# A change to a kernel

A Trainium2 kernel in raw Bass. Each change is traced through the code before it is run; then its result is given, and at the end why.

## The inputs

From the reference program:

~~~python
kernel_name = 'mk_flamingo_gated_d2_seqx_r8_f9cc7d'
~~~

The reference program's inputs, by name, type and shape:

~~~text
x: float32 [16, 64, 128]
ctx_1024: float32 [16, 64, 128]
fside_1xSxS2_0: float32 [1, 64, 64]
mask_BxS2_bk0: bool [16, 64]
g_xattn: float32 [2]
g_ffn: float32 [2]
L0_xattn_Wq: float32 [128, 128]
L0_xattn_bq: float32 [128]
L0_xattn_Wk: float32 [128, 128]
L0_xattn_bk: float32 [128]
L0_xattn_Wv: float32 [128, 128]
L0_xattn_bv: float32 [128]
L0_xattn_Wo: float32 [128, 128]
L0_xattn_bo: float32 [128]
L0_ffn_gate_w: float32 [8, 128]
L0_ffn_shared_gate: float32 [256, 128]
L0_ffn_shared_up: float32 [256, 128]
L0_ffn_shared_down: float32 [128, 256]
L0_ffn_r_gate: float32 [8, 256, 128]
L0_ffn_r_up: float32 [8, 256, 128]
L0_ffn_r_down: float32 [8, 128, 256]
L1_xattn_in_proj_w: float32 [384, 128]
L1_xattn_in_proj_b: float32 [384]
L1_xattn_out_proj_w: float32 [128, 128]
L1_xattn_out_proj_b: float32 [128]
L1_ffn_wi_w: float32 [512, 128]
L1_ffn_wo_w: float32 [128, 512]
L1_ffn_lora_As: float32 [8, 16, 128]
L1_ffn_lora_Bs: float32 [8, 512, 16]
L1_ffn_top_k_indices: int32 [2]
L1_ffn_top_k_values: float32 [2]
~~~

## The kernel

This version passes the check below. Parts that the changes do not touch are left out, as marked.

~~~python
from contextlib import ExitStack
import concourse.bass as bass
from concourse import mybir
F32 = mybir.dt.float32
BF16 = mybir.dt.bfloat16
U32 = mybir.dt.uint32
I32 = mybir.dt.int32
ALU = mybir.AluOpType
ACT = mybir.ActivationFunctionType
AX = mybir.AxisListType
B, S, D = 16, 64, 128
H, DK = 16, 8
T = B * S
P = 128
TILES = T // P
CH = 2
TPC = TILES // CH
TC = T // CH
PIECES = 4
TPP = TILES // PIECES
PAIRS = B // 2
UNITS = PAIRS * 2
HH = H // 2
HP = H // 2
HG = 4
E, F = 8, 256
SLOT_TILES = TILES + E - 1
ROW_TILES = E * TILES + SLOT_TILES - TILES
GROUPS = [(0, 4), (4, 6), (6, 8)]
ROW = D + 4
F1 = 512
FB1 = F1 // P
RANK, TOPK = 16, 2
SCALE = DK ** -0.5
EPS = 1e-5
NEG = -3.4028234663852886e38
WK, WV, BK, BV, BQ = 0, D, 2 * D, 2 * D + 1, 2 * D + 2
WQ, WO, WGATE = 2 * D + 3, 3 * D + 3, 4 * D + 3
ATT_COLS = 4 * D + 3 + E
ID, W8, THR, TRI8, JT = 0, 128, 136, 144, 208
HM = JT + 16
REG, JP = HM + HG, HM + HG + E
CONST_COLS = JP + 16
BO0, BO1, GATES, TOPV = 0, D, 2 * D, 2 * D + 4
ROW_COLS = 2 * D + 4 + TOPK
def last_bcast(ap, n):
    return bass.AP(ap.tensor, ap.offset, [list(d) for d in ap.ap] + [[0, n]])
def mid_bcast(ap, n):
    dims = [list(d) for d in ap.ap]
    return bass.AP(ap.tensor, ap.offset, dims[:1] + [[0, n]] + dims[1:])
def build(nc, x_in, ctx_in, att0, att1, consts, constb, rows, shared, rgu, rdn, ffn1, lora, topi,
          bias, mask, tok_ids, empty_in, out):
    with ExitStack() as ctx:
        def sb(name, shape, dt=F32):
            return ctx.enter_context(nc.sbuf_tensor(name, shape, dt))
        def sem(name):
            return ctx.enter_context(nc.semaphore(name))
        pair = [ctx.enter_context(nc.psum_tensor(f"pair{i}", [P, 1024], F32)) for i in range(2)]
        bank = [pair[i // 2][:, i % 2 * 512:(i % 2 + 1) * 512] for i in range(4)]
        bank += [ctx.enter_context(nc.psum_tensor(f"bank{i}", [P, 512], F32))[:, :] for i in range(4, 8)]
        heads = [pair[i][:, 256:768].rearrange("p (h k) -> p h k", h=HH) for i in range(2)]
        xs_dram = nc.dram_tensor("sorted_rows", [ROW_TILES * P, ROW], F32).ap()
        y_dram = nc.dram_tensor("routed_rows", [T, D], F32).ap()
# ... lines 64 to 76 left out
        bm = wsh[:, 0:PAIRS * S].rearrange("p (a k) -> p a k", a=PAIRS)
# ... lines 78 to 90 left out
        KT = sb("KT", [P, T])
        QT = sb("QT", [P, T])
# ... lines 93 to 96 left out
        Sa = sb("Sa", [P, 3, HH * S])
        Sx = sb("Sx", [P, 2, HH * S])
        Pe = sb("Pe", [P, 3, HH * S])
        mx = sb("mx", [P, 4, HH])
# ... lines 101 to 103 left out
        PT = big[:, :].rearrange("p (a t) -> p a t", a=HP)
        hsT = big[:, 0:2 * T].rearrange("p (f t) -> p f t", f=2)
        XS = big[:, 2 * T:2 * T + SLOT_TILES * ROW].rearrange("p (j c) -> p j c", c=ROW)
# ... lines 107 to 155 left out
        s_ve_, s_pow, s_nmr, s_xnv, s_xna, s_xT, s_xnT = map(
            sem, ("s_var", "s_pow", "s_nmr", "s_xnv", "s_xna", "s_xT", "s_xnT"))
        s_exp, s_T, s_pt, s_av, s_oT, s_op, s_res = map(
            sem, ("s_exp", "s_T", "s_pt", "s_av", "s_oT", "s_op", "s_res"))
        s_Se, s_So, s_ev, s_adde, s_addo, s_mxe, s_mxo, s_sube, s_subo = map(
            sem, ("s_Se", "s_So", "s_ev", "s_adde", "s_addo", "s_mxe", "s_mxo", "s_sube", "s_subo"))
# ... lines 162 to 171 left out
        XT_BANK = [(4, 5, 7, 7), (0, 1, 0, 1), (4, 5, 7, 7), (0, 4, 4, 4)]
        K_BANK, V_BANK = [(0, 2), (5, 0)], [(6, 7), (0, 1)]
        Q_BANK = XT_BANK[0::2]
        T_BANK, AV_BANK, OP_BANK = (4, 5), 6, 7
        SH_BANKS = [(3, 4), (6, 7), (3, 1), (6, 7)]
        SD_BANK = (4, 3)
        UP_BANKS = [(0, 1), (2, 3), (5, 6)]
        DN_BANK = (7, 4, 0, 1)
        LG_BANK = (2, 5, 2)
        ACT_HEADS = 2
        RES_X2, RES_L1 = PIECES, 2 * PIECES
        block = ctx.enter_context(nc.Block())
        def tiles(c):
            return slice(c * TPC, (c + 1) * TPC)
        def cols(c, n=TC):
            return slice(c * n, (c + 1) * n)
        def piece(a):
            return slice(a * TPP, (a + 1) * TPP)
        def stat_count(q, a):
            return PIECES * q + a + 1
        def norm_count(q, a):
            return PIECES * q + a + 1 - (2 if (q, a) >= (1, 2) else 0)
        def bank3(i, n):
            return bank[i][:, 0:n * (512 // n)].rearrange("p (a b) -> p a b", a=n)
        @block.sync
        def _(sp):
            for c in range(CH):
                sp.dma_start(ctxT[:, cols(c)], ctx_in[:, cols(c)]).then_inc(d_ctx[c], 16)
                sp.dma_start(xr[0][:, tiles(c), :], x_in.rearrange("(i p) d -> p i d", p=P)[:, tiles(c), :])\
# ... lines 201 to 220 left out
            sp.wait_ge(s_Se, PAIRS)
            sp.wait_ge(s_So, PAIRS)
            for k in range(TOPK):
                i = sp.value_load(tki[0:1, k:k + 1], min_val=0, max_val=E - 1)
# ... lines 225 to 227 left out
            def first_rows(j0, j1):
                return nc.values_load_multi_w_load_instructions(
                    row0[0:1, j0:j1], engines=[mybir.EngineType.SP], min_val=0, max_val=(ROW_TILES - 1) * P,
                    skip_runtime_bounds_check_because="the table clamps these values")[1]
# ... lines 232 to 251 left out
        def _(pool):
            links = [0]
            def link(ins):
                links[0] += 1
                ins.then_inc(g_chain, 1)
                pool.wait_ge(g_chain, links[0])
            pool.memset(nhalf[:, :], -0.5).then_inc(s_nh, 1)
            pool.wait_ge(s_nh, 1)
            def rstd_of(q, a):
                pool.wait_ge(s_ve_, stat_count(q, a))
                w = piece(a)
                pool.tensor_tensor(rstd[:, w], ve[:, w], nhalf[:, w], ALU.pow).then_inc(s_pow, 1)
            link(pool.memset(Vx[:, :, :, :], 0.0))
            for e in range(2):
                o = e * (DK + 1) + DK
                pool.memset(Vx[S * e:S * e + S, :, :, o:o + 1], 1.0).then_inc(s_zv, 1)
                pool.wait_ge(s_zv, e + 1)
            for a in (0, 1):
                rstd_of(0, a)
            def mask_keys(n, hs):
                w = (cols(1, TPP * P), cols(1))[n]
                pool.wait_ge(s_kt, n + 1)
                for h in hs:
                    m = cst[:, HM + h:HM + h + 1]
                    pool.tensor_tensor(Kx[:, h, w], KT[:, w],
                                       bass.AP(m.tensor, m.offset, [list(m.ap[0]), [0, w.stop - w.start]]), ALU.mult)\
                        .then_inc(s_kx1, 1)
            def add_bias(n):
                pool.wait_ge(s_ev, PAIRS + n + 1)
                sa = Sa[:, n % 2, :].rearrange("p (h k) -> p h k", h=HH)
                pool.tensor_tensor(sa, sa, mid_bcast(bm[:, n, :], HH), ALU.add).then_inc(s_addo, 1)
            def subtract(layer, n, hh):
                N = PAIRS * layer + n
                pool.wait_ge((s_mxe, s_mxo)[hh], (n, N)[hh] + 1)
                if N:
                    pool.wait_ge(s_exp, 2 * N - 1 + hh)
                pool.tensor_tensor(Sx[:, hh, :].rearrange("p (h k) -> p h k", h=HH),
                                   Sa[:, (2, n % 2)[hh], :].rearrange("p (h k) -> p h k", h=HH),
                                   last_bcast(mx[:, 2 * hh + n % 2, :], S), ALU.subtract)\
                    .then_inc((s_sube, s_subo)[hh], 1)
            def layer_norm(a):
                rstd_of(1, a)
                pool.wait_ge(s_pow, stat_count(1, a))
                for i in range(a * TPP, (a + 1) * TPP):
                    ins = pool.tensor_scalar(xn[:, i, :], xres[1][:, i, :], mv[:, i, 0:1], rstd[:, i:i + 1],
                                             ALU.subtract, ALU.mult)
                ins.then_inc(s_xnp, 1)
            pool.wait_ge(d_cst, 32)
            mask_keys(0, range(HG))
            mask_keys(1, range(1))
            rstd_of(0, 2)
            for n in range(PAIRS):
                if n == 7:
                    layer_norm(1)
                subtract(0, n, 1)
                if n == 0:
                    rstd_of(0, 3)
                    mask_keys(1, range(1, 2))
                if n == 1:
                    mask_keys(1, range(2, HG))
                if n == 5:
                    layer_norm(0)
            rstd_of(1, 2)
            def scatter(i):
                pool.indirect_dma_start(out=xs_dram, out_offset=bass.IndirectOffsetOnAxis(ap=slot[:, i:i + 1], axis=0),
                                        in_=xs[:, i, :], in_offset=None).then_inc(d_scat, 16)
            w = slice(*GROUPS[0])
            pool.wait_ge(s_score, 1)
            pool.tensor_tensor(xs[:, w, 0:D], xn[:, w, :], last_bcast(score[:, w], D), ALU.mult).then_inc(s_xs0, 1)
            pool.wait_ge(d_init, 16)
            pool.wait_ge(d_tok, 16)
            pool.wait_ge(s_xs0, 1)
            pool.wait_ge(s_slot, 1)
            for i in range(*GROUPS[0]):
                if i == 2:
                    rstd_of(1, 3)
                scatter(i)
            for g in range(1, len(GROUPS)):
                pool.wait_ge(s_slot, g + 1)
                pool.wait_ge(s_xs, g)
                for i in range(*GROUPS[g]):
                    scatter(i)
            for j in range(SLOT_TILES):
                pool.wait_ge(s_ys, j + 1)
                pool.indirect_dma_start(out=y_dram,
                                        out_offset=bass.IndirectOffsetOnAxis(ap=XS.bitcast(U32)[:, j, D:D + 1], axis=0),
                                        in_=ys[:, j, :], in_offset=None,
                                        bounds_check=T - 1, oob_is_err=False).then_inc(d_yscat, 16)
            for a in range(PIECES):
                rstd_of(2, a)
            add_bias(0)
            for n in range(PAIRS):
                if n in (5, 7):
                    rstd_of(3, (n - 5) // 2)
                subtract(1, n, 0)
                subtract(1, n, 1)
                if n < PAIRS - 1:
                    add_bias(n + 1)
            for a in (2, 3):
                rstd_of(3, a)
        @block.scalar
        def _(act):
            act.dma_start(wat[0][:, :], att0).then_inc(d_att0, 16)
            act.dma_start(cst[:, :], consts).then_inc(d_cst, 16)
            act.dma_start(cstb[:, :].bitcast(mybir.dt.uint16), constb).then_inc(d_cst, 16)
# ... lines 357 to 361 left out
                    act.wait_ge(s_kx0, HG - ACT_HEADS)
                    act.wait_ge(s_kx1, 2 * HG)
                act.activation(KT[:, cols(c)], bank[K_BANK[layer][c]][:, :], ACT.Identity,
                               bias=wat[layer][:, BK:BK + 1]).then_inc(s_kt, 1)
            def normalise(q, a):
                act.wait_ge(s_nmr, norm_count(q, a))
                for i in range(a * TPP + (q + 1) % 2, (a + 1) * TPP):
                    ins = act.activation(xn[:, i, :], xres[q][:, i, :], ACT.Identity,
                                         bias=nmr[:, i:i + 1], scale=rstd[:, i:i + 1])
                ins.then_inc(s_xna, 1)
            def xnT_evac(q, a):
                act.wait_ge(s_xT, PIECES * q + a + 1)
                act.activation(xnT[:, cols(a, TPP * P)], bank[XT_BANK[q][a]][:, 0:TPP * P], ACT.Copy).then_inc(s_xnT, 1)
            def xnT_evac_half(q):
                act.wait_ge(s_xT, PIECES * q + PIECES)
                act.activation(xnT[:, cols(1)], bank[XT_BANK[q][3]][:, :], ACT.Copy).then_inc(s_xnT, 2)
            def shared_tanh(n):
                act.wait_ge(s_shp, n + 1)
                if n >= 2:
                    act.wait_ge(s_shh, n - 1)
                act.activation(tnh[:, n % 2, :], bank[SH_BANKS[n][0]][:, :], ACT.Tanh, scale=0.5).then_inc(s_sht, 1)
            def v_evac(c, e):
                if e == 0:
                    act.wait_ge(s_zv, 2)
                    act.wait_ge(s_vp, c + 1)
                o = e * (DK + 1)
                src = bank[V_BANK[0][c]][S * e:S * e + S, :].rearrange("p (b a d) -> p b a d", b=HH, a=HP)
                ins = act.activation(Vx[S * e:S * e + S, c * HH:(c + 1) * HH, :, o:o + DK], src, ACT.Copy)
                if e == 1:
                    ins.then_inc(s_ve, 1)
            def oT_evac(layer, n):
                act.wait_ge(s_ot, PAIRS * layer + n + 1)
                act.activation(oT[:, cols(n, P)], bank[OP_BANK][:, 2 * P:3 * P], ACT.Identity,
                               bias=wat[layer][:, BV:BV + 1]).then_inc(s_oT, 1)
            def score_tanh(g):
                w = slice(*GROUPS[g])
                act.wait_ge(s_lmax, g + 1)
                act.activation(th[:, w], lmax[:, w], ACT.Tanh, scale=0.5).then_inc(s_th, 1)
            def relu1(s):
                act.wait_ge(s_z, s + 1)
                if s >= 2:
                    act.wait_ge(s_h1, s - 1)
                act.activation(r1[:, s % 2, :], bank[UP_BANKS[s % 3][1]][:, :], ACT.Relu).then_inc(s_r1, 1)
            def score_evac(layer, n):
                act.wait_ge(s_So, PAIRS * layer + n + 1)
                if n >= 2:
                    act.wait_ge(s_subo, PAIRS * layer + n - 1)
                act.activation(Sa[:, n % 2, :].rearrange("p (h k) -> p h k", h=HH), heads[1], ACT.Copy).then_inc(s_ev, 1)
            def exp(layer, n, hh):
                u, U = 2 * n + hh, UNITS * layer + 2 * n + hh
                act.wait_ge((s_sube, s_subo)[hh], PAIRS * layer + n + 1)
                if U >= 3:
                    act.wait_ge(s_T, U - 2)
                act.activation(Pe[:, u % 3, :], Sx[:, hh, :], ACT.Exp).then_inc(s_exp, 1)
            def pt_evac(layer, n, hh):
                act.wait_ge(s_T, UNITS * layer + 2 * n + hh + 1)
                act.activation(PT[:, 4 * hh:4 * hh + 4, cols(n, P)],
                               bank3(T_BANK[hh], 4), ACT.Copy).then_inc(s_pt, 1)
            def attention(layer):
                q = 2 * layer + 1
                score_evac(layer, 0)
                if layer == 0:
                    v_evac(0, 0)
                for n in range(PAIRS):
                    if n == 2:
                        xnT_evac_half(2 * layer)
                    if n >= 1:
                        exp(layer, n - 1, 1)
                    if n == 1 and layer == 0:
                        for e in range(2):
                            v_evac(1, e)
                    if layer == 0:
                        exp(0, n, 0)
                    if n == 0 and layer == 0:
                        v_evac(0, 1)
                    if n < PAIRS - 1:
                        score_evac(layer, n + 1)
                    if layer == 1:
                        exp(1, n, 0)
                    if n >= 1:
                        pt_evac(layer, n - 1, 1)
                    if n == 1:
                        normalise(2 * layer, 2)
                    pt_evac(layer, n, 0)
                    if n == 1:
                        normalise(2 * layer, 3)
                    if n >= 2:
                        oT_evac(layer, n - 2)
                    if n == 6 and layer == 1:
                        normalise(q, 0)
                    if n == 7:
                        xnT_evac(q, 0)
                        if layer == 0:
                            xnT_evac(q, 1)
                        else:
                            normalise(q, 1)
                exp(layer, PAIRS - 1, 1)
                pt_evac(layer, PAIRS - 1, 1)
                oT_evac(layer, 6)
                if layer == 0:
                    score_tanh(0)
                    normalise(q, 2)
                    xnT_evac(q, 2)
                    oT_evac(0, 7)
                    shared_tanh(0)
                    score_tanh(1)
                    normalise(q, 3)
                    shared_tanh(1)
                    xnT_evac(q, 3)
                    score_tanh(2)
# ... lines 472 to 525 left out
        def _(dve):
            links = [0]
            def link(ins):
                links[0] += 1
                ins.then_inc(v_chain, 1)
                dve.wait_ge(v_chain, links[0])
# ... lines 532 to 541 left out
            def mean_rstd(q, a):
                dve.wait_ge(s_pow, stat_count(q, a))
                w = piece(a)
                dve.scalar_tensor_tensor(out=nmr[:, w], in0=mv[:, w, 0], scalar=-1.0,
                                         in1=rstd[:, w], op0=ALU.mult, op1=ALU.mult).then_inc(s_nmr, 1)
            def normalise(q, a):
                mean_rstd(q, a)
                i = a * TPP
                dve.tensor_scalar(xn[:, i, :], xres[q][:, i, :], mv[:, i, 0:1], rstd[:, i:i + 1],
                                  ALU.subtract, ALU.mult).then_inc(s_xnv, 1)
            def v_evac(c):
                dve.wait_ge(s_vp, CH + c + 1)
                for e in range(2):
                    o = e * (DK + 1)
                    src = bank[V_BANK[1][c]][S * e:S * e + S, :].rearrange("p (b a d) -> p b a d", b=HH, a=HP)
                    ins = dve.tensor_copy(Vx[S * e:S * e + S, c * HH:(c + 1) * HH, :, o:o + DK], src)
                ins.then_inc(s_ve, 1)
            def q_evac(layer, a, n=1):
                dve.wait_ge(s_qp, PIECES * layer + a + n)
                dve.tensor_scalar(QT[:, a * TPP * P:(a + n) * TPP * P], bank[Q_BANK[layer][a]][:, 0:n * TPP * P],
                                  wat[layer][:, BQ:BQ + 1], SCALE, ALU.add, ALU.mult).then_inc(s_qt, n)
            def unit_e(layer, n):
                dve.wait_ge(s_Se, PAIRS * layer + n + 1)
                m = mx[:, n % 2, :]
                if layer == 0:
                    link(dve.tensor_reduce(m, heads[0], AX.X, ALU.max))
                    if n >= 1:
                        dve.wait_ge(s_exp, 2 * n - 1)
                    dve.tensor_tensor(Sx[:, 0, :].rearrange("p (h k) -> p h k", h=HH), heads[0],
                                      last_bcast(m, S), ALU.subtract).then_inc(s_sube, 1)
                else:
                    sa = Sa[:, 2, :].rearrange("p (h k) -> p h k", h=HH)
                    if n >= 1:
                        dve.wait_ge(s_sube, PAIRS + n)
                    dve.tensor_tensor(sa, heads[0], mid_bcast(bm[:, n, :], HH), ALU.add).then_inc(s_adde, 1)
                    dve.wait_ge(s_adde, n + 1)
                    dve.tensor_reduce(m, sa, AX.X, ALU.max).then_inc(s_mxe, 1)
            def max_o(layer, n):
                if layer == 0:
                    dve.wait_ge(s_ev, n + 1)
                else:
                    dve.wait_ge(s_addo, n + 1)
                dve.tensor_reduce(mx[:, 2 + n % 2, :], Sa[:, n % 2, :].rearrange("p (h k) -> p h k", h=HH),
                                  AX.X, ALU.max).then_inc(s_mxo, 1)
            def norm(layer, n):
                N = PAIRS * layer + n
                dve.wait_ge(s_av, N + 1)
                if N >= 2:
                    dve.wait_ge(s_ot, N - 1)
                av = bank[AV_BANK][:, 0:H * (DK + 1)].rearrange("p (h c) -> p h c", h=H)
                link(dve.reciprocal(rinv[:, n % 2, :], av[:, :, DK]))
                dve.tensor_tensor(On[:, n % 2, :].rearrange("p (h d) -> p h d", h=H), av[:, :, 0:DK],
                                  last_bcast(rinv[:, n % 2, :], DK), ALU.mult).then_inc(s_on, 1)
            def add_out(layer, a):
                dve.wait_ge(s_op, PAIRS * layer + TPP * (a + 1))
                dve.scalar_tensor_tensor(out=xres[2 * layer + 1][:, piece(a), :],
                                         in0=bank[OP_BANK][:, 0:TPP * D].rearrange("p (i d) -> p i d", i=TPP),
                                         scalar=tg[:, layer:layer + 1], in1=xres[2 * layer][:, piece(a), :],
                                         op0=ALU.mult, op1=ALU.add).then_inc(s_res, 1)
            def out_stats(layer, a):
                dve.wait_ge(s_res, (0, RES_L1)[layer] + a + 1)
                stats(2 * layer + 1, a)
            def pick(g):
                t0, t1 = GROUPS[g]
                w, n = slice(t0, t1), t1 - t0
                lg = bank[LG_BANK[g]][:, 0:n * E].rearrange("p (i e) -> p i e", e=E)
                dve.wait_ge(s_lg, g + 1)
                dve.tensor_reduce(lmax[:, w], lg, AX.X, ALU.max).then_inc(s_lmax, 1)
                dve.wait_ge(s_lmax, g + 1)
                link(dve.tensor_tensor(eq[:, w, :], lg, last_bcast(lmax[:, w], E), ALU.is_equal))
                link(dve.tensor_tensor(wv[:, w, :], eq[:, w, :], mid_bcast(cst[:, W8:W8 + E], n), ALU.mult))
                link(dve.tensor_reduce(fmx[:, w], wv[:, w, :], AX.X, ALU.max))
                dve.tensor_tensor(oh[:, w, :], wv[:, w, :], last_bcast(fmx[:, w], E), ALU.is_equal).then_inc(s_oh, 1)
                dve.wait_ge(s_th, g + 1)
                dve.tensor_scalar(score[:, w], th[:, w], 0.5, 0.5, ALU.mult, ALU.add).then_inc(s_score, 1)
# ... lines 617 to 620 left out
            def place(g):
                t0, t1 = GROUPS[g]
                w, n = slice(t0, t1), t1 - t0
                pre = bank[LG_BANK[g]][:, 64:64 + n * E].rearrange("p (i e) -> p i e", e=E)
                dve.wait_ge(s_pre, g + 1)
                link(dve.tensor_tensor(slo[:, w, :], pre, oh[:, w, :], ALU.mult))
                with nc.allow_low_precision(reason="one whole number and zeros"):
                    dve.tensor_reduce(slot[:, w], slo[:, w, :], AX.X, ALU.add).then_inc(s_slot, 1)
            def sum_groups(g):
                w = slice(0, GROUPS[g][0])
                dve.wait_ge(s_oh, g)
                with nc.allow_low_precision(reason="counts up to 8"):
                    dve.tensor_reduce(ohs[:, g, :], oh[:, w, :].rearrange("p i e -> p e i"), AX.X, ALU.add)\
                        .then_inc(s_ohs, 1)
            def tile_table():
# ... lines 636 to 645 left out
                link(dve.tensor_reduce(row0f[:, :], tbj[:, :, :], AX.X, ALU.add))
                dve.tensor_tensor(row0[:, :], row0f[:, :], cst[0:1, JP:JP + SLOT_TILES], ALU.add).then_inc(s_row, 1)
                link(dve.tensor_reduce(tef[:, :], tej[:, :, :], AX.X, ALU.add))
                dve.tensor_scalar(teo[:, :], tef[:, :], float(E - 1), float(2 * D), ALU.min, ALU.mult).then_inc(s_te, 1)
            def attention(layer, step):
                q = 2 * layer + 1
                for n in range(PAIRS):
                    unit_e(layer, n)
                    if n in (4, 6):
                        add_out(layer, n // 2 - 2)
                    if n in (6, 7) and layer == 1:
                        mean_rstd(q, n - 6)
                    if n == 2:
                        q_evac(layer, 2, 2)
                    if layer == 1:
                        max_o(layer, n)
                    if n >= 2:
                        norm(layer, n - 2)
                    if layer == 0:
                        max_o(layer, n)
                    if n == 0:
                        q_evac(layer, 1)
                        if layer == 0:
                            stats(0, 3)
                            dve.wait_ge(s_tg, 1)
                    if n == 1:
                        for a in (2, 3):
                            normalise(2 * layer, a)
                    if n in (4, 6):
                        out_stats(layer, n // 2 - 2)
                norm(layer, 6)
                add_out(layer, 2)
                out_stats(layer, 2)
                if layer == 0:
                    pick(0)
                    mean_rstd(q, 2)
                    norm(0, 7)
                    sum_groups(1)
                    place(0)
                    add_out(0, 3)
                    out_stats(0, 3)
                    pick(1)
                    sum_groups(2)
# ... lines 689 to 694 left out
                    scale_rows(2)
                    place(2)
                    tile_table()
                    step(2)
                    step(3)
                else:
                    norm(1, 7)
                    mean_rstd(q, 2)
                    step(0)
                    add_out(1, 3)
                    out_stats(1, 3)
                    mean_rstd(q, 3)
                    step(1)
# ... lines 708 to 715 left out
            def ffn1_step(s):
# ... lines 717 to 721 left out
                dve.scalar_tensor_tensor(out=h1T[:, f, cols(c)], in0=r1[:, s % 2, :], scalar=row[:, TOPV + 1:TOPV + 2],
                                         in1=r0[:, s % 2, :], op0=ALU.mult, op1=ALU.add).then_inc(s_h1, 1)
            dve.memset(zb[:, :], 0.0).then_inc(s_zb, 1)
            dve.wait_ge(d_x[0], 16)
# ... lines 726 to 795 left out
        def _(pe):
            def mm(o, l, r, first=True, last=True, **k):
                return pe.matmul(o, l, r, start=first, stop=last, **k)
            def keep_warm(b, n):
                for _ in range(n):
                    mm(bank[b][0:32, :].rearrange("p (a c) -> p a c", c=32), zb[:, :], mid_bcast(zb[:, :], TC // 32))
            def k_proj(layer, chunks=range(CH)):
                for c in chunks:
# ... lines 804 to 808 left out
                    else:
                        pe.wait_ge(s_xnT, PIECES + 3)
                    mm(bank[K_BANK[layer][c]][:, :], wat[layer][:, WK:WK + D], ctxT[:, cols(c)]).then_inc(s_kp, 1)
            def v_proj(layer, c):
# ... lines 813 to 819 left out
            def xn_transpose(q, a):
                n = PIECES * q + a + 1
                if q % 2:
                    if a == 0:
                        if q == 1:
                            pe.wait_ge(s_sube, PAIRS)
                        else:
                            pe.wait_ge(s_adde, PAIRS)
                    elif q == 3 and a == 1:
                        pe.wait_ge(s_pt, 2 * UNITS - 1)
                    elif a > 1:
                        pe.wait_ge(s_xnT, n - 1)
                else:
                    pe.wait_ge(s_xnv, PIECES * (q // 2) + a + 1)
                if q == 0 and a == 2:
                    pe.wait_ge(s_ve, 2)
                if q == 1 and a < 2:
                    pe.wait_ge(s_xnp, a + 1)
                else:
                    pe.wait_ge(s_xna, norm_count(q, a))
                o = TPP * P if q % 2 == 0 and a == 3 else 0
                for k in range(TPP):
                    ins = pe.transpose(bank[XT_BANK[q][a]][:, o + k * P:o + (k + 1) * P], xn[:, a * TPP + k, :], ident)
                ins.then_inc(s_xT, 1)
            def q_proj(layer, a, n=1):
                pe.wait_ge(s_xnT, PIECES * 2 * layer + a + n)
                mm(bank[Q_BANK[layer][a]][:, 0:n * TPP * P], wat[layer][:, WQ:WQ + D],
                   xnT[:, a * TPP * P:(a + n) * TPP * P]).then_inc(s_qp, n)
            def scores(layer, n, hh):
                if n >= 1:
                    if hh == 1:
                        pe.wait_ge(s_ev, PAIRS * layer + n)
                    elif layer == 0:
                        pe.wait_ge(s_sube, n)
                    else:
                        pe.wait_ge(s_adde, n)
                for g in range(2):
                    w = slice(32 * (2 * hh + g), 32 * (2 * hh + g + 1))
                    for r in range(2):
                        b = 2 * n + r
                        o = pair[hh][S * r:S * r + S, 256 * (g + 1):256 * (g + 2)]
                        ins = mm(o.rearrange("p (h k) -> p h k", h=HG), QT[w, b * S:(b + 1) * S],
                                 Kx[w, :, b * S:(b + 1) * S])
                ins.then_inc((s_Se, s_So)[hh], 1)
            def transposes(layer, n, hh):
                u, U = 2 * n + hh, UNITS * layer + 2 * n + hh
                if u == 1:
                    pe.wait_ge(s_qt, PIECES * layer + 2)
                pe.wait_ge(s_exp, U + 1)
                if U >= 2:
                    pe.wait_ge(s_pt, U - 1)
                for m in range(4):
                    ins = pe.transpose(bank[T_BANK[hh]][:, m * P:(m + 1) * P], Pe[:, u % 3, m * P:(m + 1) * P], ident)
                ins.then_inc(s_T, 1)
            def values(layer, bp):
                pe.wait_ge(s_pt, UNITS * layer + 2 * bp + 2)
                pe.wait_ge(s_ve, CH * layer + bp // (PAIRS // CH) + 1)
                if bp >= 1:
                    pe.wait_ge(s_on, PAIRS * layer + bp)
                for a in range(HP):
                    for r in range(2):
                        b = 2 * bp + r
                        ins = mm(bank[AV_BANK][S * r:S * r + S, a * 2 * (DK + 1):(a + 1) * 2 * (DK + 1)],
                                 PT[:, a, b * S:(b + 1) * S], Vx[:, b, a, :])
                ins.then_inc(s_av, 1)
            def o_transpose(layer, n):
                pe.wait_ge(s_on, PAIRS * layer + n + 1)
                if n == 0:
                    pe.wait_ge(s_qt, PIECES * (layer + 1))
                elif n % TPP == 0:
                    pe.wait_ge(s_res, (0, RES_L1)[layer] + n // TPP)
                pe.transpose(bank[OP_BANK][:, 2 * P:3 * P], On[:, n % 2, :], ident).then_inc(s_ot, 1)
            def out_proj(layer, n):
                pe.wait_ge(s_oT, PAIRS * layer + n + 1)
                o = bank[OP_BANK][:, n % TPP * D:(n % TPP + 1) * D]
                b = (BO0, BO1)[layer]
                mm(o, ident, row[:, b:b + D], last=False)
                mm(o, oT[:, n * P:(n + 1) * P], wat[layer][:, WO:WO + D], first=False).then_inc(s_op, 1)
            def attention(layer, step):
# ... lines 899 to 902 left out
                for n in range(-1, PAIRS):
                    if n < PAIRS - 1:
                        if (n + 1) % TPP == 0:
                            pe.wait_ge(s_qt, PIECES * layer + (n + 1) // TPP + 1)
                        if layer == 0:
                            if n == -1:
# ... lines 909 to 921 left out
                            v_proj(0, 1)
                            pe.wait_ge(d_row, 16)
                    if n == 2:
                        q_proj(layer, 2, 2)
                    if n == 0 and layer == 1:
                        keep_warm(AV_BANK, 10)
                    if n >= 1:
                        transposes(layer, n - 1, 1)
                    if n >= 0:
                        transposes(layer, n, 0)
                    if n == 0 and layer == 0:
                        pe.wait_ge(s_qt, 2)
                        keep_warm(T_BANK[1], 8)
                    if n >= 3:
                        o_transpose(layer, n - 2)
                    if n >= 1:
                        values(layer, n - 1)
                    if n == 1:
                        xn_transpose(2 * layer, 2)
                        xn_transpose(2 * layer, 3)
                    if n == 2:
                        o_transpose(layer, 0)
                    if n >= 2:
                        out_proj(layer, n - 2)
                xn_transpose(q, 0)
                if layer == 0:
                    xn_transpose(q, 1)
                    logits(0)
                    transposes(0, 7, 1)
                    o_transpose(0, 6)
                    values(0, 7)
                    out_proj(0, 6)
                    ranks(0)
                    xn_transpose(q, 2)
                    o_transpose(0, 7)
                    step(0, (0,))
                    out_proj(0, 7)
                    logits(1)
                    step(0, (1,))
                    step(1)
                    ranks(1)
                    keep_warm(XT_BANK[q][3], 2)
                    xn_transpose(q, 3)
                    k_proj(1, (0,))
                    logits(2)
                    k_proj(1, (1,))
                    ranks(2)
                    step(2)
                    step(3)
                    shared_down(0)
                else:
                    pe.wait_ge(s_xnT, PIECES * q + 1)
                    keep_warm(XT_BANK[q][0], 3)
                    transposes(1, 7, 1)
                    o_transpose(1, 6)
                    values(1, 7)
                    out_proj(1, 6)
                    xn_transpose(q, 1)
                    step(0)
                    o_transpose(1, 7)
                    out_proj(1, 7)
                    step(1)
                    xn_transpose(q, 2)
            pe.wait_ge(s_zb, 1)
            keep_warm(2, 9)
            pe.wait_ge(d_att0, 16)
            k_proj(0)
            pe.wait_ge(d_cst, 32)
            xn_transpose(0, 0)
            q_proj(0, 0)
            xn_transpose(0, 1)
            v_proj(0, 0)
            def shared_up(n, halves=(0, 1)):
                c, f = n // 2, n % 2
                if n == 0:
                    pe.wait_ge(d_sh, 16)
                    pe.wait_ge(s_ev, PAIRS)
                    pe.wait_ge(s_pt, UNITS - 1)
                if n == 1:
                    pe.wait_ge(s_on, PAIRS)
                    pe.wait_ge(s_res, PIECES)
                if n >= 2:
                    pe.wait_ge(s_shh, n - 1)
                pe.wait_ge(s_xnT, PIECES + 2 * c + 2)
                for k in halves:
                    ins = mm(bank[SH_BANKS[n][k]][:, :], wsh[:, k * F + f * P:k * F + (f + 1) * P], xnT[:, cols(c)])
                if k == 1:
                    ins.then_inc(s_shp, 1)
            def ffn1_up(s):
                c, f = s // FB1, s % FB1
                pe.wait_ge(s_xnT, PIECES * 3 + 2 * c + 2)
                if s == 0:
                    pe.wait_ge(s_we, TOPK)
                    pe.wait_ge(s_adde, PAIRS)
                if s == 1:
                    pe.wait_ge(s_ev, 2 * PAIRS)
                if s == 2:
                    pe.wait_ge(s_pt, 2 * UNITS)
                    pe.wait_ge(s_on, 2 * PAIRS)
                if s >= 3:
                    pe.wait_ge(s_h1, s - 2)
                for k in range(TOPK):
                    ins = mm(bank[UP_BANKS[s % 3][k]][:, :], weff[:, k, f * P:(f + 1) * P], xnT[:, cols(c)])
                ins.then_inc(s_z, 1)
            def logits(g):
                t0, t1 = GROUPS[g]
                if g == 0:
                    pe.wait_ge(s_ev, PAIRS)
                if g == 1:
                    pe.wait_ge(s_pt, UNITS)
                if g == 2:
                    pe.wait_ge(s_slot, 1)
                n = t1 - t0
                pre = bank[LG_BANK[g]][:, 64:64 + n * E].rearrange("p (i e) -> p i e", e=E)
                mm(pre, ones_bf, mid_bcast(region, n), skip_group_check=True)
                if g:
                    pe.wait_ge(s_ohs, g)
                    mm(pre, ones_bf, mid_bcast(ohs[:, g, :], n), first=False, skip_group_check=True)
                if g == len(GROUPS) - 1:
                    mm(bank[LG_BANK[g]][:, 128:128 + E], ones_bf, ohs[:, g, :], first=False, skip_group_check=True)
                pe.wait_ge(s_xnT, PIECES + t1 // TPP)
                for i in range(t0, t1):
                    ins = mm(bank[LG_BANK[g]][:, (i - t0) * E:(i - t0 + 1) * E], xnT[:, i * P:(i + 1) * P],
                             wat[0][:, WGATE:WGATE + E], first=False, skip_group_check=True)
                ins.then_inc(s_lg, 1)
            def ranks(g):
                t0, t1 = GROUPS[g]
                n = t1 - t0
                flat = lambda ap: ap.rearrange("p i e -> p (i e)")
                pre = bank[LG_BANK[g]][:, 64:64 + n * E]
                cnt = bank[LG_BANK[g]][:, 128:128 + E]
                pe.wait_ge(s_oh, g + 1)
                ins = mm(pre, tri, flat(oh[:, t0:t1, :]), first=False, skip_group_check=True)
                for s in range(1, n):
                    ins = mm(pre[:, s * E:n * E], ones_bf, flat(oh[:, t0:t1 - s, :]), first=False, skip_group_check=True)
                if g == len(GROUPS) - 1:
                    for i in range(t0, t1):
                        ins = mm(cnt, ones_bf, oh[:, i, :], first=False, skip_group_check=True)
                ins.then_inc(s_pre, 1)
            def shared_down(c):
                pe.wait_ge(s_shh, (2, 4)[c])
                for i in range(TPC):
                    t = c * TPC + i
                    for f in range(2):
                        ins = mm(bank[SD_BANK[c]][:, i * D:(i + 1) * D], hsT[:, f, t * P:(t + 1) * P],
                                 wsh[:, 2 * F + f * D:2 * F + (f + 1) * D], first=(f == 0), last=(f == 1))
                ins.then_inc(s_sdn, 1)
# ... lines 1069 to 1139 left out
_ORDER = ["x_in", "ctx_in", "att0", "att1", "consts", "constb", "rows", "shared", "rgu", "rdn", "ffn1", "lora",
# ... lines 1141 to 1143 left out
    def col(v):
        return v.reshape(-1, 1)
# ... lines 1146 to 1191 left out
def kernel(**inputs):
# ... lines 1193 to 1199 left out
    for name in _ORDER:
        a = _np.ascontiguousarray(packed[name])
        arrays[name] = a
        args.append(nc.dram_tensor(name, a.shape, _mybir.dt.from_np(a.dtype), kind="ExternalInput").ap())
    out = nc.dram_tensor("out", (T, D), F32, kind="ExternalOutput").ap()
# ... lines 1205 to 1208 left out
~~~

## The check

Each version is built for the chip and then run in the instruction-level simulator with its race detector on. The run must end, and the outputs must be finite and agree with the reference within bounds. A version can fail by a data race, a semaphore race, a deadlock, NaN or inf, wrong values, a read of memory that it has not written, or a refusal by the build. The simulator fills memory that was never written with NaN and refuses most reads of bytes that still belong to an earlier tile.

## Change 1, to the kernel above

~~~diff
--- before.py
+++ after.py
@@ -191,6 +191,10 @@
             return PIECES * q + a + 1
         def norm_count(q, a):
             return PIECES * q + a + 1 - (2 if (q, a) >= (1, 2) else 0)
+        def evac_count(layer, n):
+            return (0, PAIRS - 1)[layer] + n + 1
+        def poured(n):
+            return n in (1, 3, 5)
         def bank3(i, n):
             return bank[i][:, 0:n * (512 // n)].rearrange("p (a b) -> p a b", a=n)
         @block.sync
@@ -277,12 +281,12 @@
                                        bass.AP(m.tensor, m.offset, [list(m.ap[0]), [0, w.stop - w.start]]), ALU.mult)\
                         .then_inc(s_kx1, 1)
             def add_bias(n):
-                pool.wait_ge(s_ev, PAIRS + n + 1)
+                pool.wait_ge(s_ev, evac_count(1, n))
                 sa = Sa[:, n % 2, :].rearrange("p (h k) -> p h k", h=HH)
                 pool.tensor_tensor(sa, sa, mid_bcast(bm[:, n, :], HH), ALU.add).then_inc(s_addo, 1)
             def subtract(layer, n, hh):
                 N = PAIRS * layer + n
-                pool.wait_ge((s_mxe, s_mxo)[hh], (n, N)[hh] + 1)
+                pool.wait_ge((s_mxe, s_mxo)[hh], n + 1 if hh == 0 else evac_count(layer, n))
                 if N:
                     pool.wait_ge(s_exp, 2 * N - 1 + hh)
                 pool.tensor_tensor(Sx[:, hh, :].rearrange("p (h k) -> p h k", h=HH),
@@ -300,17 +304,15 @@
             mask_keys(0, range(HG))
             mask_keys(1, range(1))
             rstd_of(0, 2)
-            for n in range(PAIRS):
-                if n == 7:
-                    layer_norm(1)
+            for n in range(PAIRS - 1):
                 subtract(0, n, 1)
                 if n == 0:
                     rstd_of(0, 3)
                     mask_keys(1, range(1, 2))
                 if n == 1:
                     mask_keys(1, range(2, HG))
-                if n == 5:
-                    layer_norm(0)
+                if n >= 5:
+                    layer_norm(n - 5)
             rstd_of(1, 2)
             def scatter(i):
                 pool.indirect_dma_start(out=xs_dram, out_offset=bass.IndirectOffsetOnAxis(ap=slot[:, i:i + 1], axis=0),
@@ -339,14 +341,15 @@
                                         bounds_check=T - 1, oob_is_err=False).then_inc(d_yscat, 16)
             for a in range(PIECES):
                 rstd_of(2, a)
-            add_bias(0)
             for n in range(PAIRS):
-                if n in (5, 7):
-                    rstd_of(3, (n - 5) // 2)
+                if n == 6:
+                    rstd_of(3, 0)
                 subtract(1, n, 0)
-                subtract(1, n, 1)
                 if n < PAIRS - 1:
+                    subtract(1, n, 1)
+                if poured(n + 1):
                     add_bias(n + 1)
+            rstd_of(3, 1)
             for a in (2, 3):
                 rstd_of(3, a)
         @block.scalar
@@ -365,7 +368,7 @@
                                bias=wat[layer][:, BK:BK + 1]).then_inc(s_kt, 1)
             def normalise(q, a):
                 act.wait_ge(s_nmr, norm_count(q, a))
-                for i in range(a * TPP + (q + 1) % 2, (a + 1) * TPP):
+                for i in range(a * TPP + (q % 2 == 0 and (q, a) < (2, 2)), (a + 1) * TPP):
                     ins = act.activation(xn[:, i, :], xres[q][:, i, :], ACT.Identity,
                                          bias=nmr[:, i:i + 1], scale=rstd[:, i:i + 1])
                 ins.then_inc(s_xna, 1)
@@ -403,6 +406,8 @@
                     act.wait_ge(s_h1, s - 1)
                 act.activation(r1[:, s % 2, :], bank[UP_BANKS[s % 3][1]][:, :], ACT.Relu).then_inc(s_r1, 1)
             def score_evac(layer, n):
+                if layer == 1 and not poured(n):
+                    return
                 act.wait_ge(s_So, PAIRS * layer + n + 1)
                 if n >= 2:
                     act.wait_ge(s_subo, PAIRS * layer + n - 1)
@@ -427,42 +432,41 @@
                         xnT_evac_half(2 * layer)
                     if n >= 1:
                         exp(layer, n - 1, 1)
+                    if n >= 3 and n % TPP:
+                        oT_evac(layer, n - 3)
                     if n == 1 and layer == 0:
                         for e in range(2):
                             v_evac(1, e)
-                    if layer == 0:
-                        exp(0, n, 0)
+                    exp(layer, n, 0)
                     if n == 0 and layer == 0:
                         v_evac(0, 1)
-                    if n < PAIRS - 1:
+                    if n < PAIRS - 1 - (layer == 0):
                         score_evac(layer, n + 1)
-                    if layer == 1:
-                        exp(1, n, 0)
                     if n >= 1:
                         pt_evac(layer, n - 1, 1)
                     if n == 1:
                         normalise(2 * layer, 2)
+                    if n == PAIRS - 1:
+                        exp(layer, n, 1)
                     pt_evac(layer, n, 0)
                     if n == 1:
                         normalise(2 * layer, 3)
-                    if n >= 2:
+                    if n >= 3 and n % TPP:
                         oT_evac(layer, n - 2)
                     if n == 6 and layer == 1:
                         normalise(q, 0)
-                    if n == 7:
-                        xnT_evac(q, 0)
-                        if layer == 0:
-                            xnT_evac(q, 1)
-                        else:
-                            normalise(q, 1)
-                exp(layer, PAIRS - 1, 1)
+                xnT_evac(q, 0)
                 pt_evac(layer, PAIRS - 1, 1)
                 oT_evac(layer, 6)
                 if layer == 0:
+                    xnT_evac(q, 1)
+                else:
+                    normalise(q, 1)
+                if layer == 0:
+                    oT_evac(0, 7)
                     score_tanh(0)
                     normalise(q, 2)
                     xnT_evac(q, 2)
-                    oT_evac(0, 7)
                     shared_tanh(0)
                     score_tanh(1)
                     normalise(q, 3)
@@ -577,12 +581,34 @@
                     dve.wait_ge(s_adde, n + 1)
                     dve.tensor_reduce(m, sa, AX.X, ALU.max).then_inc(s_mxe, 1)
             def max_o(layer, n):
+                N = PAIRS * layer + n
+                m = mx[:, 2 + n % 2, :]
+                sa = Sa[:, n % 2, :].rearrange("p (h k) -> p h k", h=HH)
+                sx = Sx[:, 1, :].rearrange("p (h k) -> p h k", h=HH)
+                if (layer, n) == (0, PAIRS - 1):
+                    dve.wait_ge(s_So, N + 1)
+                    dve.wait_ge(s_subo, N - 1)
+                    link(dve.tensor_reduce(m, heads[1], AX.X, ALU.max))
+                    dve.wait_ge(s_exp, 2 * N)
+                    dve.tensor_tensor(sx, heads[1], last_bcast(m, S), ALU.subtract).then_inc(s_subo, 1)
+                    return
                 if layer == 0:
-                    dve.wait_ge(s_ev, n + 1)
+                    dve.wait_ge(s_ev, evac_count(0, n))
+                elif poured(n):
+                    dve.wait_ge(s_addo, (n + 1) // 2)
                 else:
-                    dve.wait_ge(s_addo, n + 1)
-                dve.tensor_reduce(mx[:, 2 + n % 2, :], Sa[:, n % 2, :].rearrange("p (h k) -> p h k", h=HH),
-                                  AX.X, ALU.max).then_inc(s_mxo, 1)
+                    dve.wait_ge(s_So, N + 1)
+                    if n >= 2:
+                        dve.wait_ge(s_subo, N - 1)
+                    dve.tensor_tensor(sa, heads[1], mid_bcast(bm[:, n, :], HH), ALU.add).then_inc(s_ev, 1)
+                    dve.wait_ge(s_ev, evac_count(1, n))
+                ins = dve.tensor_reduce(m, sa, AX.X, ALU.max)
+                if n < PAIRS - 1:
+                    ins.then_inc(s_mxo, 1)
+                else:
+                    link(ins)
+                    dve.wait_ge(s_exp, 2 * N)
+                    dve.tensor_tensor(sx, sa, last_bcast(m, S), ALU.subtract).then_inc(s_subo, 1)
             def norm(layer, n):
                 N = PAIRS * layer + n
                 dve.wait_ge(s_av, N + 1)
@@ -651,18 +677,15 @@
                 q = 2 * layer + 1
                 for n in range(PAIRS):
                     unit_e(layer, n)
-                    if n in (4, 6):
+                    if n == 6 and layer == 1:
+                        mean_rstd(q, 0)
+                    if n in (5, 7):
                         add_out(layer, n // 2 - 2)
-                    if n in (6, 7) and layer == 1:
-                        mean_rstd(q, n - 6)
-                    if n == 2:
+                    if n == 3:
                         q_evac(layer, 2, 2)
-                    if layer == 1:
-                        max_o(layer, n)
+                    max_o(layer, n)
                     if n >= 2:
                         norm(layer, n - 2)
-                    if layer == 0:
-                        max_o(layer, n)
                     if n == 0:
                         q_evac(layer, 1)
                         if layer == 0:
@@ -670,16 +693,21 @@
                             dve.wait_ge(s_tg, 1)
                     if n == 1:
                         for a in (2, 3):
-                            normalise(2 * layer, a)
-                    if n in (4, 6):
+                            if layer == 0:
+                                normalise(0, a)
+                            else:
+                                mean_rstd(2, a)
+                    if n in (5, 7):
                         out_stats(layer, n // 2 - 2)
                 norm(layer, 6)
+                if layer == 1:
+                    mean_rstd(q, 1)
                 add_out(layer, 2)
                 out_stats(layer, 2)
+                norm(layer, 7)
                 if layer == 0:
                     pick(0)
                     mean_rstd(q, 2)
-                    norm(0, 7)
                     sum_groups(1)
                     place(0)
                     add_out(0, 3)
@@ -698,7 +726,6 @@
                     step(2)
                     step(3)
                 else:
-                    norm(1, 7)
                     mean_rstd(q, 2)
                     step(0)
                     add_out(1, 3)
@@ -830,7 +857,7 @@
                     elif a > 1:
                         pe.wait_ge(s_xnT, n - 1)
                 else:
-                    pe.wait_ge(s_xnv, PIECES * (q // 2) + a + 1)
+                    pe.wait_ge(s_xnv, min(PIECES * (q // 2) + a + 1, PIECES + 2))
                 if q == 0 and a == 2:
                     pe.wait_ge(s_ve, 2)
                 if q == 1 and a < 2:
@@ -848,7 +875,7 @@
             def scores(layer, n, hh):
                 if n >= 1:
                     if hh == 1:
-                        pe.wait_ge(s_ev, PAIRS * layer + n)
+                        pe.wait_ge(s_ev, evac_count(layer, n - 1))
                     elif layer == 0:
                         pe.wait_ge(s_sube, n)
                     else:
@@ -925,6 +952,8 @@
                         q_proj(layer, 2, 2)
                     if n == 0 and layer == 1:
                         keep_warm(AV_BANK, 10)
+                    if n >= 4 and n % TPP == 0:
+                        out_proj(layer, n - 3)
                     if n >= 1:
                         transposes(layer, n - 1, 1)
                     if n >= 0:
@@ -932,32 +961,35 @@
                     if n == 0 and layer == 0:
                         pe.wait_ge(s_qt, 2)
                         keep_warm(T_BANK[1], 8)
-                    if n >= 3:
+                    if n >= 3 and n % TPP:
+                        out_proj(layer, n - 3)
                         o_transpose(layer, n - 2)
                     if n >= 1:
                         values(layer, n - 1)
                     if n == 1:
                         xn_transpose(2 * layer, 2)
                         xn_transpose(2 * layer, 3)
-                    if n == 2:
-                        o_transpose(layer, 0)
-                    if n >= 2:
-                        out_proj(layer, n - 2)
+                    if n >= 2 and n % TPP == 0:
+                        o_transpose(layer, n - 2)
                 xn_transpose(q, 0)
                 if layer == 0:
+                    keep_warm(XT_BANK[q][1], 2)
+                    transposes(0, 7, 1)
+                    out_proj(0, 5)
+                    o_transpose(0, 6)
+                    keep_warm(XT_BANK[q][1], 2)
+                    values(0, 7)
                     xn_transpose(q, 1)
+                    out_proj(0, 6)
                     logits(0)
-                    transposes(0, 7, 1)
-                    o_transpose(0, 6)
-                    values(0, 7)
-                    out_proj(0, 6)
+                    keep_warm(3, 1)
+                    o_transpose(0, 7)
+                    keep_warm(3, 2)
+                    out_proj(0, 7)
                     ranks(0)
                     xn_transpose(q, 2)
-                    o_transpose(0, 7)
-                    step(0, (0,))
-                    out_proj(0, 7)
+                    step(0)
                     logits(1)
-                    step(0, (1,))
                     step(1)
                     ranks(1)
                     keep_warm(XT_BANK[q][3], 2)
@@ -970,17 +1002,21 @@
                     step(3)
                     shared_down(0)
                 else:
-                    pe.wait_ge(s_xnT, PIECES * q + 1)
-                    keep_warm(XT_BANK[q][0], 3)
+                    keep_warm(1, 3)
                     transposes(1, 7, 1)
+                    out_proj(1, 5)
                     o_transpose(1, 6)
+                    keep_warm(1, 2)
                     values(1, 7)
+                    xn_transpose(q, 1)
                     out_proj(1, 6)
-                    xn_transpose(q, 1)
+                    keep_warm(1, 3)
+                    o_transpose(1, 7)
+                    keep_warm(1, 2)
+                    out_proj(1, 7)
                     step(0)
-                    o_transpose(1, 7)
-                    out_proj(1, 7)
                     step(1)
+                    keep_warm(7, 2)
                     xn_transpose(q, 2)
             pe.wait_ge(s_zb, 1)
             keep_warm(2, 9)
@@ -995,7 +1031,7 @@
                 c, f = n // 2, n % 2
                 if n == 0:
                     pe.wait_ge(d_sh, 16)
-                    pe.wait_ge(s_ev, PAIRS)
+                    pe.wait_ge(s_subo, PAIRS)
                     pe.wait_ge(s_pt, UNITS - 1)
                 if n == 1:
                     pe.wait_ge(s_on, PAIRS)
@@ -1014,7 +1050,7 @@
                     pe.wait_ge(s_we, TOPK)
                     pe.wait_ge(s_adde, PAIRS)
                 if s == 1:
-                    pe.wait_ge(s_ev, 2 * PAIRS)
+                    pe.wait_ge(s_ev, evac_count(1, PAIRS - 1))
                 if s == 2:
                     pe.wait_ge(s_pt, 2 * UNITS)
                     pe.wait_ge(s_on, 2 * PAIRS)
@@ -1026,7 +1062,7 @@
             def logits(g):
                 t0, t1 = GROUPS[g]
                 if g == 0:
-                    pe.wait_ge(s_ev, PAIRS)
+                    pe.wait_ge(s_subo, PAIRS)
                 if g == 1:
                     pe.wait_ge(s_pt, UNITS)
                 if g == 2:
~~~

### Trace

1. Hunks in order.
- Helpers `evac_count`, `poured`.
- Pool: `add_bias` and `subtract` waits. Layer 0 loses subtract(0,7,1), layer 1 loses subtract(1,7,1). `layer_norm` and `rstd_of` move. `add_bias` runs only for n = 1, 3, 5.
- ACT: `normalise` start index. `score_evac` is skipped for layer 1 unless poured, and for (0,7). `exp`, `oT_evac` and `xnT_evac` move.
- DVE: `max_o` reads PSUM `heads[1]` for (0,7) and for unpoured layer 1, and now increments s_ev and s_subo. q_evac, add_out, norm and mean_rstd move.
- PE: s_xnv, s_ev and s_subo waits. out_proj and o_transpose move. `keep_warm` is added on banks 1, 3 and 7.

2. s_ev now has two writers. Can a wait be met by the wrong one? Layer 0 gives 7 (n = 0..6). In layer 1 `evac_count(1, n)` = n+8: DVE n=0 → 8, ACT n=1 → 9, DVE n=2 → 10, and so on to ACT n=5 → 13, DVE n=6 → 14, n=7 → 15. ACT n=1 waits s_So >= 10, and scores(1,1,1) first waits `evac_count(layer, n - 1)` = 8. DVE n=2 waits s_So >= 11, behind s_ev >= 9. Each increment follows the previous one through PE, so that wait in `scores` closes it.

3. s_subo: Pool gives 7 in layer 0 and DVE the eighth. DVE waits `s_exp, 2 * N` = 14. That count is exp(0,6,1), which itself waits s_subo >= 7. Layer 1: s_exp >= 30 is exp(1,6,1), behind s_subo >= 15. Both are ordered. The same waits free Sx[:,1].

4. Sa and mx reuse. For (0,7), mx[:,3] was last read by subtract(0,5,1), s_subo 6 = N-1. For (1,0), Sa[:,0] is written without a subo wait. Its last reader on Pool is subtract(0,6,1), already behind DVE through s_exp >= 14. For (1,7), s_subo >= 14 is subtract(1,5,1). For poured n=3, ACT waits s_subo >= 10, which is subtract(1,1,1). The DVE same-engine read after write of Sa is behind `dve.wait_ge(s_ev, evac_count(1, n))`, and mx is behind `link`. DVE has only one PSUM tensor input in each new operation, since bm is SBUF. These hold.

5. s_addo: poured 1, 3, 5 give 1, 2, 3, matching (n+1)//2. s_mxo: 7 from layer 0, then n+8 for n <= 6, matching `evac_count`. s_xnv: four in q=0, two in q=2, total 6 = PIECES+2. ACT now starts at index 0 for (2,2) and (2,3), so it writes the rows DVE dropped. s_nmr still counts 4, 2, 4, then 11 for (3,0).

6. Deadlock in the loop? PE trip 2: o_transpose(0) waits s_qt 4. DVE q_evac at n=3 needs q_proj(2,2), issued earlier in trip 2, and scores(3), at its top. PE trip 4: o_transpose(2) waits s_res 1. DVE add_out(0) at n=5 needs s_op 2, and out_proj(1) is earlier in trip 4; unit_e(5) needs scores(5), at the top. Trip 6: o_transpose(4) waits s_res 2, and out_proj(3) comes before it. ACT trip 7: oT_evac(4) needs that transpose, whose DVE dependency is s_exp 13, given in ACT trip 6. No cycle.

7. Deadlock in the tails? Layer 0: o_transpose(6) waits s_res 3. add_out(2) needs s_op 6, from out_proj(5) just above, and norm(6) needs values(6), issued in trip 7. values(7) needs pt_evac(7,1), after xnT_evac(1,0). logits(0) needs s_xnT 6, from xnT_evac(1,1), which now precedes oT_evac(0,7). Pool layer_norm(1) waits the stats from DVE trip 7, after subtract(0,6,1) has been issued. Layer 1: rstd_of(3,0) at Pool n=6 needs stats from DVE n=5, and add_bias(5) precedes it. No cycle in the printed lines.

8. keep_warm on bank 1, layer 0: heads[0] covers banks 0 and 1. xn_transpose(1,0) waits s_sube >= 8, raised by the last DVE read of heads[0]. Both calls precede xn_transpose(1,1). Closed. Bank 3: logits(0) has waited `s_subo, PAIRS`, raised by the DVE subtraction that reads heads[1]; shared_up(0) overwrites the bank afterwards. Closed. Bank 1 in layer 1: xn_transpose(3,0) waits `s_adde, PAIRS`, and every call precedes ffn1_up(0). Closed.

9. keep_warm(7,2), layer 1. Bank 7 is OP_BANK. The call writes `bank[b][0:32, :]`, partitions 0-31 and all 512 columns, from zb, which DVE set to 0.0. What still needs that bank? PE order is out_proj(1,6), o_transpose(1,7), out_proj(1,7), step(0), step(1), keep_warm(7,2). out_proj(1,6) and (1,7) write columns 0:128 and 128:256. Their reader is add_out(1,3): `dve.wait_ge(s_op, PAIRS * layer + TPP * (a + 1))` = 16, then `in0=bank[OP_BANK][:, 0:TPP * D]`, all partitions, columns 0:256. It signals s_res = 8+4 = 12.

10. Does PE wait for s_res 12 before keep_warm? o_transpose(1,7) has 7 % 2 = 1, so no s_res wait; o_transpose(1,6) waited for 11 only. The binding of `step` is in left-out lines; the printed function of the right shape is ffn1_up. ffn1_up(0) waits s_xnT >= 14, s_we, s_adde >= 16 as far as the code asks (`PAIRS`, 8). That constant needs a check: s_adde is raised only in layer 1, so its total is 8 and the 16 just written is wrong; the wait is for 8. ffn1_up(1) waits s_xnT >= 14 and s_ev >= 15. s_xnT 14 is xnT_evac(3,1), which depends on stats(3,1), not on add_out(1,3). None carries s_res 12.

11. DVE order makes it worse: norm(1,7), mean_rstd(q,2), `step(0)`, then add_out(1,3). The DVE step for unit 0 consumes results of ffn1_up(0) (r1 comes after s_z 1 through relu1). PE needs nothing from it before ffn1_up(1), since the s_h1 wait begins at s >= 3. So PE runs two more matmuls and goes straight on to bank 7, while DVE still has its step ahead of the add_out read. xn_transpose(3,2) follows keep_warm, so its waits cannot help, and it asks only s_xnT 14.

12. The write and the read share bank 7, partitions 0-31, columns 0:256, on different engines. The Trainium skill's PSUM page asks for a semaphore guard by bank and quadrant, and says the hardware does not arbitrate. The likely order also turns the projections of tiles 6 and 7 into zeros on 32 partitions, so wrong values would follow if the race were not reported.

13. Weighing: the s_ev and s_subo sharing closes by the chains through `scores` and s_exp, and no deadlock was found. keep_warm(7,2) against add_out(1,3) has no order in any printed line, and wrong values would be only its consequence. The remaining doubt is a hidden wait in the left-out `step` binding. Forecast: the race detector reports a data race on bank 7.

Verdict before the run: it fails with a data race (chance of passing: 6 in 100).

### Result

The version failed with a data race.

~~~text
PsumBankConflict: PSUM bank conflict (core 0): DVE READ(bank7) and the earlier PE WRITE(bank7) both use PSUM bank 7, partitions 0-31, and nothing orders them: the earlier instruction is PE instruction #881 and engine DVE is only synchronized with PE instructions through #877.
Prior Instruction I-3142 :  PE Matmult out=[dt.float32@bank7_set:[[512, 32], [1, 512]]] in=[dt.bfloat16@zb_set:[[32, 128], [0, 16], [1, 32]], dt.bfloat16@zb_set:[[32, 128], [1, 32]]] start_tensor_calc=True stop_tensor_calc=True tile_size=(128, 32) tile_position=(0, 0) 
Current Instruction I-1585 : DVE TensorScalarPtr wait:S[s_op]>=16 out=[dt.float32@xr1_set+768:[[1024, 128], [1, 256]]] in=[dt.float32@bank7_set:[[512, 128], [1, 256]], dt.float32@tg_set+1:[[4, 128], [1, 1]], dt.float32@xr0_set+768:[[1024, 128], [1, 256]]] op0=AluOpType.mult reverse0=False op1=AluOpType.add reverse1=False apply_transpose=False is_tensor_scalar_addr=False is_scalar_tensor_tensor=True is_tensor_tensor_scan=False negate_second_output=False  update:S[s_res]++1
~~~

## Trying a fix

Steps 9 to 12 found it. PE #881 is a Matmult from `keep_warm(7, 2)`; the current instruction is add_out(1,3), waiting `S[s_op]>=16`. DVE is synchronized only through PE #877, and PE never waits for s_res 12. The warming needs a bank whose readers have finished.

~~~diff
--- before.py
+++ after.py
@@ -1017,5 +1017,5 @@
                     step(0)
                     step(1)
-                    keep_warm(7, 2)
+                    keep_warm(XT_BANK[q][2], 2)
                     xn_transpose(q, 2)
             pe.wait_ge(s_zb, 1)
~~~

The warming now writes bank 4. Its last readers there are pt_evac(1,7,0), covered by s_pt 31, and xnT_evac(3,1), covered by s_xnT 14, which ffn1_up waits for if it is the hidden `step`. `xn_transpose(q, 2)` then overwrites the columns it uses. Bank 7 stays intact for add_out and no wait is added, so no new cycle. The doubts are that binding and a later fault the race hid in the left-out tail. Chance of passing: 88 in 100.

The patched version passed the check.

The passing run bears out moving the filler: the filler no longer writes bank 7, where `add_out(1, 3)` still has to read the results of `out_proj(1, 6)` and `out_proj(1, 7)`. This cures the fault, adds no wait and keeps both filler matmuls. "PE never waits for s_res 12" is too broad: no printed PE wait before the filler asks for it, and the left-out tail is unseen. The cover on bank 4 assumed that `step` is ffn1_up, a guess at left-out lines. The patched version was not run on a chip.

## Why change 1 failed

The Trainium skill's PSUM page wants two engines kept apart by bank and quadrant. Before the change, `xn_transpose(q, 2)` followed `step(1)` directly and wrote bank 4, so these lines put nothing into `OP_BANK` between `out_proj(1, 7)` and the DVE read.

A chip could be harmed: for accesses that overlap in time that page reports a collision error and wrong reads, and a filler that runs before the read replaces the results of tiles 6 and 7 on partitions 0-31 with zeros (not run).

The trace in hindsight. The forecast was right. Steps 9 to 11 decided it: s_op 16 lets the DVE read start, while PE has asked for s_res 11, not 12.

Step 10 first writes "s_adde >= 16 as far as the code asks"; the code's `pe.wait_ge(s_adde, PAIRS)` asks for 8, and the step itself corrects this. Step 11 says that `xn_transpose(3, 2)` asks only s_xnT 14; it also waits for s_xna 13 (`norm_count(3, 2)`), but this too comes after the filler.

Steps 10 and 11 leaned on the left-out `step` binding; the result settles that no hidden wait orders this pair. The zeros named in step 12 were never reached as a reported fault. The patched version keeps the shared s_ev and s_subo chains and the bank 1 and 3 fillers, and the check raised nothing there.

To carry over. When a dummy matmul is added to fill idle PE time, find the last reader of its bank and quadrant on another engine and the PE wait, before the filler, for that reader's increment or for one ordered after it. The wait that lets the reader start does not protect what it reads.
